# A change to a kernel

A Trainium2 kernel in raw Bass. Each change is traced through the code before it is run; then its result is given, and at the end why.

## The inputs

From the reference program:

~~~python
kernel_name = 'mk_lm_tower_d1_tok_ids256_r4_24edc1'
~~~

The reference program's inputs, by name, type and shape:

~~~text
x: int32 [64, 128]
fside_BS_t: float32 [64, 128]
L0_tok_weight: float32 [64, 256]
L0_attn_Wq: float32 [64, 512]
L0_attn_Wk: float32 [64, 512]
L0_attn_Wv: float32 [64, 512]
L0_attn_Wo: float32 [512, 64]
L0_ffn_router_w1: float32 [64, 32]
L0_ffn_router_b1: float32 [32]
L0_ffn_router_w2: float32 [32, 6]
L0_ffn_router_b2: float32 [6]
L0_ffn_expert_w1: float32 [6, 64, 64]
L0_ffn_expert_b1: float32 [6, 64]
L0_ffn_expert_w2: float32 [6, 64, 64]
L0_ffn_expert_b2: float32 [6, 64]
L0_ffn_expert_w3: float32 [6, 64, 64]
L0_ffn_expert_b3: float32 [6, 64]
~~~

## The kernel

This version passes the check below. Parts that the changes do not touch are left out, as marked.

~~~python
from contextlib import ExitStack
import concourse.bass as bass
from concourse import mybir
F32 = mybir.dt.float32
F32R = mybir.dt.float32r
BF16 = mybir.dt.bfloat16
I32 = mybir.dt.int32
ALU = mybir.AluOpType
ACT = mybir.ActivationFunctionType
AX = mybir.AxisListType
P = 128
D = 64
HEADS = 8
NV = 256
VK = NV // P
NB = 64
S = 128
E = 6
PAIRS = E // 2
EPS = 1e-5
SCALE = float(D) ** 0.5
CG = 8
NG = NV // CG
FB = 16
NF = D // FB
UG = 8
UNITS = NF * NG // UG
UPF = NG // UG
GS_RING, G2_RING, BD_RING = 3, 4, 3
UH = UG // 2
NC = 16
BH = NB // 2
HEAD_ORDER = (0, 2, 4, 6, 1, 3, 5, 7)
T_BANKS = (2, 3, 4, 0)
BANK_ORDER = (0, 2, 1, 3)
QT = 4
TB = 8
STEPS = NB // TB
TOK = TB * S
HT = TOK // 2
RT = 15
LAG = 2
RING = 4
H_RING = 5
C_ID, C_IOTA, C_MASK, C_SEL, C_BM, C_TIE, C_CA, C_CB, C_END = (
    0, 128, 130, 138, 138 + 192, 334, 370, 370 + NC, 370 + 2 * NC)
A_BITS, B_BITS = 0x33, 0xCC
def home(r, m):
    return 4 * (m // 2) + 2 * r + m % 2
def build(nc, x_flat, x_t, consts, tab, wk, wqt, wvt, wo, rw1, rb1, rw2, rb2,
          w1, b1, w2, b2, w3, b3, out):
    vo_dram = nc.dram_tensor("vo_scratch", (NV, HEADS, D), F32, kind="Internal").ap()
    gate_dram = nc.dram_tensor("gate_scratch", (RING, E, TOK), F32, kind="Internal").ap()
    ids_dram = nc.dram_tensor("ids_scratch", (1, NB * S), BF16, kind="Internal").ap()
    with ExitStack() as ctx:
        def sem(name):
            return ctx.enter_context(nc.semaphore(name))
        def sb(name, shape, dt=F32, where=ctx):
            return where.enter_context(nc.sbuf_tensor(name, shape, dt))
        PS = ctx.enter_context(nc.psum_tensor("PS", [P, 8, 512], F32))
        cst = sb("cst", [P, C_END])
        ident = cst[:, C_ID:C_ID + P]
        table = sb("table", [P, VK, D])
        xt_i = sb("xt_i", [P, NB], I32)
        Htab = sb("Htab", [P, VK, NB, D])
        Hmid, Hlo = sb("Hmid", [P, VK, NB, D], BF16), sb("Hlo", [P, VK, NB, D], BF16)
        rb1_s = sb("rb1_s", [P, 1])
        rb2_s = sb("rb2_s", [P, E])
        R1 = sb("R1", [P, D // 2])
        R2 = sb("R2", [P, 4 * E])
        W1s = sb("W1s", [P, E * D])
        b1_s, nb2_s = sb("b1_s", [P, 2, PAIRS]), sb("nb2_s", [P, PAIRS])
        W2s = sb("W2s", [P, PAIRS, 2, D])
        W3s = sb("W3s", [P, PAIRS, D])
        BB = sb("BB", [D, 2, D], F32R)
        mhalf = sb("mhalf", [P, TB])
        xb = [sb(f"xb{i}", [P, TOK], BF16) for i in range(2)]
        att = ExitStack()
        A = sb("A", [P, NG // 2, NV], F32, att)
        VOr = sb("VOr", [P, NG // 2, D], F32, att)
        BD = [sb(f"BD{i}", [P, UH, QT, FB], F32, att) for i in range(BD_RING)]
# ... lines 82 to 84 left out
        b3f = sb("b3f", [D, D], F32, att)
        b3hi, b3lo = sb("b3hi", [D, D], F32R, att), sb("b3lo", [D, D], F32, att)
        b3t = sb("b3t", [D, 2, D], F32, att)
        selb2 = sb("selb2", [P, PAIRS, D], F32, att)
        lnt = sb("lnt", [P, 6, VK], F32, att)
        nT = sb("nT", [P, NV], F32, att)
        cnt = sb("cnt", [P, VK, NB], F32, att)
        Gs = [sb(f"Gs{i}", [P, QT, 2 * NV], F32, att) for i in range(GS_RING)]
        O1 = [sb(f"O1{i}", [P, 512], F32, att) for i in range(2)]
        rem = sb("rem", [P, VK, NB, FB], F32, att)
        G2 = [sb(f"G2{i}", [P, FB, NV], F32, att) for i in range(2)]
        setup = ExitStack()
        xc0 = sb("xc0", [P, VK, D], F32, setup)
        sq0 = sb("sq0", [P, VK, D], F32, setup)
        nn0 = sb("nn0", [P, VK, 2, D], F32, setup)
        wk_s = sb("wk_s", [P, 4, P], F32, setup)
        wqt_s = sb("wqt_s", [P, 4, P], F32, setup)
        wvt_s = sb("wvt_s", [P, 4, D], F32, setup)
        wo_s = sb("wo_s", [P, HEADS, D], F32, setup)
        WVO = sb("WVO", [P, HEADS, D], F32, setup)
        VOs = sb("VOs", [P, VK, HEADS * D], F32, setup)
        kT = sb("kT", [P, 4, NV], F32, setup)
        TS = sb("TS", [P, NG, CG, HEADS], F32, setup)
        xa, xc_ = sb("xa", [P, NB], I32, setup), sb("xc_", [P, NB], I32, setup)
        OHa, OHb = sb("OHa", [P, NB, NC], BF16, setup), sb("OHb", [P, NB, NC], BF16, setup)
        cnt_l = sb("cnt_l", [D, NC, BH], F32, setup)
        setup.close()
        G2 += [sb(f"G2{i}", [P, FB, NV], F32, att) for i in range(2, G2_RING)]
        att.close()
        OH = [sb(f"OH{i}", [P, VK, TOK], BF16) for i in range(2)]
        rem_s = [sb(f"rem_s{i}", [P, VK, TB, FB]) for i in range(2)]
        H2 = [sb(f"H2{i}", [P, TB, D]) for i in range(H_RING)]
        xc = sb("xc", [P, TB, D])
        sq = sb("sq", [P, TB, D])
        nrm = sb("nrm", [P, TB // 2, 2, D])
        st = sb("st", [P, 4, TB])
        X2 = [sb(f"X2{i}", [P, HT]) for i in range(RING)]
        RH = sb("RH", [P, TOK // 4])
        lg = sb("lg", [P, TB, E])
        lead, beats = sb("lead", [P, TB, E, E]), sb("beats", [P, TB, E, E])
        rank = sb("rank", [P, TB, E])
        ex, second, g1, both = (sb(n, [P, TB, E]) for n in ("ex", "second", "g1", "both"))
        gate = sb("gate", [P, TB, E])
        rt = sb("rt", [P, 8, TB])
        GT = [sb(f"GT{i}", [TB * E, P]) for i in range(2)]
        WB = [sb(f"WB{i}", [P, PAIRS, TOK]) for i in range(RING)]
        GG = [sb(f"GG{i}", [D, HT]) for i in range(RING)]
        GP = sb("GP", [D, HT], F32R)
        H1 = [sb(f"H1{q}", [P, TOK]) for q in range(PAIRS)]
        H2g = [sb(f"H2g{q}", [P, TOK]) for q in range(PAIRS)]
        OT = sb("OT", [P, HT])
        Y = [sb(f"Y{i}", [P, TB, D]) for i in range(2)]
# ... lines 137 to 144 left out
        vo_st, vo_ld = [sem(f"vo_st{k}") for k in range(VK)], [sem(f"vo_ld{k}") for k in range(VK)]
        oh_ready, cnt_ps, cnt_sb, cnt_ld = sem("oh_ready"), sem("cnt_ps"), sem("cnt_sb"), sem("cnt_ld")
        lg_ps, a_ready = sem("lg_ps"), sem("a_ready")
        bias_ps, sel_dve, bias_dve = sem("bias_ps"), sem("sel_dve"), sem("bias_dve")
        bd_ready, g_ps, gs_act, gs_dve = (sem(n) for n in ("bd_ready", "g_ps", "gs_act", "gs_dve"))
        sent = [[sem(f"sent{i}{j}") for j in range(4)] for i in range(GS_RING)]
        o_ps, o_sb, ot_ps, h_tab = (sem(n) for n in ("o_ps", "o_sb", "ot_ps", "h_tab"))
        x_ld = [sem(f"x_ld{i}") for i in range(2)]
        oh_b, h_ps, h_sb = sem("oh_b"), sem("h_ps"), sem("h_sb")
        rem_ok, mid_ok, lo_ok, cut_dve, cut_pool = (sem(n) for n in ("rem_ok", "mid_ok", "lo_ok", "cut_dve", "cut_pool"))
        ln_dve, ln_act, ln_pool = sem("ln_dve"), sem("ln_act"), sem("ln_pool")
        x_ps, x_sb, rh_ps, rh_sb = (sem(n) for n in ("x_ps", "x_sb", "rh_ps", "rh_sb"))
        rl_ps, rt_dve, ex_act, gate_ready, gt_ps, gt_sb = (sem(n) for n in (
            "rl_ps", "rt_dve", "ex_act", "gate_ready", "gt_ps", "gt_sb"))
        gate_st = [sem(f"gate_st{i}") for i in range(2)]
        wb_ld = [[sem(f"wb_ld{i}{q}") for q in range(PAIRS)] for i in range(RING)]
        gg_ld = [sem(f"gg_ld{i}") for i in range(RING)]
        gg_zero, gp_hi, gp_ready = sem("gg_zero"), sem("gp_hi"), sem("gp_ready")
        l1_ps, h1_sb, l2_ps, h2_sb, l3_ps, ot_sb, y_ps, y_sb = (sem(n) for n in (
            "l1_ps", "h1_sb", "l2_ps", "h2_sb", "l3_ps", "ot_sb", "y_ps", "y_sb"))
        y_st = [sem(f"y_st{i}") for i in range(2)]
        B_G, B_LG, B_O, B_OT = 0, 4, 4, 6
        B_H, B_X, B_L1, B_L2, B_Y = 0, 1, 3, 5, 7
        def x_load(eng, i):
            eng.dma_start(xb[i % 2][:], ids_dram[:, i * TOK:(i + 1) * TOK].broadcast_to([P, TOK]))\
               .then_inc(x_ld[i % 2], 16)
        def send_unit(eng, n):
            half = n // 2
            if half == 2 and n % 2 == 0:
                eng.wait_ge(cnt_ld, 32)
            if half >= G2_RING and n % 2 == 0:
                eng.wait_ge(o_ps, 4 * ((half - G2_RING) // 2 + 1))
            for m in BANK_ORDER:
                eng.wait_ge(gs_dve if m >= 2 else gs_act, 2 * n + m % 2 + 1)
                first = home(n % 2, m)
                eng.dma_start(G2[half % G2_RING][first::8, :, :],
                              Gs[n % GS_RING][:, m, :]).then_inc(sent[n % GS_RING][m], 16)
        def bank_sent(eng, n, m):
            eng.wait_ge(sent[n % GS_RING][m], 16 * (n // GS_RING + 1))
        def part_of(tab, i):
            return tab[:, :, i * TB:(i + 1) * TB, :].rearrange("p k b f -> p k (b f)")
        def upper(ap):
            return ap.bitcast(BF16).rearrange("p k b (f two) -> p k b f two", two=2)[:, :, :, :, 1]
        def last_of(ap, i):
            return ap[:, :, i * TB:(i + 1) * TB, (NF - 1) * FB:]
        def two_banks(b):
            return PS[:, b:b + 2, :].rearrange("p b n -> p (b n)")
        def l2_bank(q):
            return B_X if q == 2 else B_L2
        def contraction_after(n):
            fg, r = divmod(n, UPF)
            if fg == 0 or r < 2:
                return ()
            m = 4 * (fg - 1) + 2 * (r - 2)
            return (m, m + 1)
        def o_bank(m):
            return B_O + m % 2 if m < 4 * NF - 2 else B_G + m % 2
        def over(ap, n):
            return ap.unsqueeze(2).broadcast_to([ap.shape[0], ap.shape[1], n])
        def head_pair(ap, b):
            h = HEAD_ORDER[2 * b]
            return ap[:, :, :, h:h + 3:2].rearrange("p g c h -> p h g c")
        block = ctx.enter_context(nc.Block())
        @block.sync
        def _(sp):
            sp.dma_start(table[:], tab.rearrange("(k p) d -> p k d", p=P)).then_inc(ld_tab, 16)
            sp.dma_start(cst[:], consts).then_inc(ld_c, 16)
            for u in range(2):
                sp.dma_start(wk_s[u * D:(u + 1) * D], wk.rearrange("d (q m) -> d q m", m=P)).then_inc(ld_k, 16)
# ... lines 214 to 229 left out
            sp.wait_ge(cnt_sb, 2)
            for u in range(2):
                sp.dma_start(cnt[:, :, u * BH:(u + 1) * BH],
                             cnt_l[32 * u:32 * u + NC].rearrange("a (n k) b -> a n k b", k=VK)).then_inc(cnt_ld, 16)
            sp.wait_ge(ids_st, 16)
            x_load(sp, 0)
            x_load(sp, 1)
            sp.wait_ge(oh_b, VK)
            x_load(sp, 2)
            sp.wait_ge(oh_b, VK * 2)
            x_load(sp, 3)
            for i in range(STEPS + LAG):
                if i < STEPS:
                    if i + 4 < STEPS:
                        sp.wait_ge(oh_b, VK * (i + 3))
                        x_load(sp, i + 4)
                    sp.wait_ge(gt_sb, i + 1)
                    if i >= RING:
                        for q in range(PAIRS):
                            sp.wait_ge(wb_ld[i % RING][q], 32 * (i // RING))
                        sp.wait_ge(gg_ld[i % RING], 128 * (i // RING))
                    sp.dma_start(gate_dram[i % RING].rearrange("e (t k) -> t e k", k=S),
                                 GT[i % 2][:]).then_inc(gate_st[i % 2], 16)
                    sp.wait_ge(gate_st[i % 2], 16 * (i // 2 + 1))
                    if i >= RING:
                        sp.wait_ge(h2_sb, PAIRS * (i - RING + 1))
                        sp.wait_ge(gp_ready, i - RING + 1)
                    for q in range(PAIRS):
                        for e in range(2):
# ... lines 259 to 269 left out
                if i >= LAG:
                    s = i - LAG
                    sp.wait_ge(y_sb, s + 1)
                    sp.dma_start(out[s * TB:(s + 1) * TB].rearrange("t p f -> p t f"),
                                 Y[s % 2][:]).then_inc(y_st[s % 2], 16)
            for i in range(2):
                sp.wait_ge(y_st[i], 16 * (STEPS // 2))
        @block.gpsimd
        def _(pool):
            pool.memset(mhalf[:], -0.5).then_inc(const_ready, 1)
            for u in range(2):
                pool.dma_start(W2s[u * D:(u + 1) * D].rearrange("h q e f -> h (q e) f"),
                               w2.rearrange("e h f -> h e f")).then_inc(ld_w2, 16)
            pool.wait_ge(ln0, 4)
            pool.tensor_scalar(lnt[:, 2, :], lnt[:, 1, :], 1.0 / D, EPS, ALU.mult, ALU.add).then_inc(ln0_pool, 1)
            pool.wait_ge(ln0_pool, 1)
            pool.wait_ge(const_ready, 1)
            pool.tensor_tensor(lnt[:, 3, :], lnt[:, 2, :], mhalf[:, 0:VK], ALU.pow).then_inc(ln0_pool, 1)
            for n in range(UNITS):
                send_unit(pool, n)
            pool.wait_ge(o_ps, NF * 4)
            pool.wait_ge(h_tab, NF * 4 * VK)
            for i in range(RING):
                pool.memset(GG[i][:], 0.0).then_inc(gg_zero, 1)
            def cut(i):
                pool.tensor_tensor(rem_s[1][:], last_of(Htab[:], i), last_of(upper(Htab[:]), i), ALU.subtract)\
                    .then_inc(cut_pool, 1)
                pool.wait_ge(cut_pool, 3 * i - 2)
                pool.tensor_copy(last_of(Hmid[:], i), rem_s[1][:]).then_inc(cut_pool, 1)
                pool.wait_ge(cut_pool, 3 * i - 1)
                pool.tensor_tensor(last_of(Hlo[:], i), rem_s[1][:], last_of(Hmid[:], i), ALU.subtract)\
                    .then_inc(cut_pool, 1)
            def normalise(i):
                pool.wait_ge(ln_dve, 4 * i + 3)
                pool.wait_ge(cut_pool, 3 * min(i + 1, STEPS - 1))
                if i - 2 >= LAG:
                    pool.wait_ge(gp_ready, i - 1 - LAG)
                pool.tensor_scalar(st[:, 2, :], st[:, 1, :], EPS, None, ALU.add).then_inc(ln_pool, 1)
                pool.wait_ge(ln_pool, 2 * i + 1)
                pool.tensor_tensor(st[:, 3, :], st[:, 2, :], mhalf[:], ALU.pow).then_inc(ln_pool, 1)
            pool.wait_ge(gg_zero, RING)
            cut(1)
            normalise(0)
            pool.wait_ge(ln_pool, 2)
            cut(2)
            for i in range(STEPS + LAG):
                s = i - LAG
                if i + 1 < STEPS:
                    normalise(i + 1)
                if s >= 0:
                    pool.wait_ge(gp_hi, s + 1)
                    if i + 1 < STEPS:
                        pool.wait_ge(ln_pool, 2 * (i + 2))
                    elif s >= 1:
                        pool.wait_ge(gp_ready, s)
                    pool.tensor_tensor(GP[32:D], GG[s % RING][32:D], GP[32:D].bitcast(F32), ALU.subtract)\
                        .then_inc(gp_ready, 1)
                if i + 3 < STEPS:
                    if s >= 0:
                        pool.wait_ge(gp_ready, s + 1)
                    else:
                        pool.wait_ge(ln_pool, 2 * (i + 2))
                    cut(i + 3)
        @block.scalar
        def _(act):
            act.dma_start(xt_i[:], x_t).then_inc(ld_x, 16)
            act.dma_start(ids_i[:], x_flat.rearrange("o (b s) -> (o b) s", s=S)).then_inc(ld_ids, 16)
            act.dma_start(wvt_s[:], wvt.rearrange("(q p) d -> p q d", p=P)).then_inc(ld_v, 16)
            act.dma_start(wo_s[:], wo.rearrange("p (h o) -> p h o", o=D)).then_inc(ld_o, 16)
            act.dma_start(b1_s[:], b1).then_inc(ld_b, 16)
            act.dma_start(b2_s[:], b2).then_inc(ld_b, 16)
            act.dma_start(b3_s[:], b3).then_inc(ld_b, 16)
            act.dma_start(W3s[:], w3.rearrange("(q p) o -> p q o", p=P)).then_inc(ld_w3, 16)
            act.wait_ge(nT_ps, 1)
            act.activation(nT[:], PS[:, 6, 0:NV], ACT.Copy).then_inc(nT_sb, 1)
            act.wait_ge(wvo_ps, 1)
            for odd in range(2):
                act.activation(WVO[:, odd::2, :], PS[:, 5 + 2 * odd, 0:4 * D].rearrange("p (h o) -> p h o", o=D),
                               ACT.Copy).then_inc(wvo_sb, 1)
            for k in range(VK):
                act.wait_ge(vo_ps, k + 1)
                act.activation(VOs[:, k, :], PS[:, 6 + k, :], ACT.Copy).then_inc(vo_sb, 1)
            for b, n in ((0, 1), (1, 3)):
                act.wait_ge(t_ps, n)
# ... lines 354 to 360 left out
            def o_evac(m):
                act.wait_ge(o_ps, m + 1)
                if m >= 2:
                    act.wait_ge(ot_ps, m - 1)
                act.activation(O1[m % 2][:], PS[:, o_bank(m), :], ACT.Relu).then_inc(o_sb, 1)
            def middle(q, k):
                act.wait_ge(rem_ok, VK * q + k + 1)
                act.activation(Hmid[:, k, :, q * FB:(q + 1) * FB], rem[:, k], ACT.Copy).then_inc(mid_ok, 1)
            for n in range(UNITS):
                for j in (0, 1):
                    if n >= GS_RING:
                        bank_sent(act, n - GS_RING, j)
                    act.wait_ge(g_ps, QT * n + BANK_ORDER.index(j) + 1)
                    act.activation(Gs[n % GS_RING][:, j, :], PS[:, B_G + j, :], ACT.Copy).then_inc(gs_act, 1)
                if n % UPF in (1, 2) and n > 2 * UPF:
                    middle(n // UPF - 2, n % UPF - 1)
# ... lines 377 to 382 left out
            def relu1(s, q):
                act.wait_ge(l1_ps, PAIRS * s + q + 1)
                if s >= 1:
                    act.wait_ge(l2_ps, PAIRS * (s - 1) + q + 1)
                for u in range(2):
                    ins = act.activation(H1[q][:, u * HT:(u + 1) * HT], PS[:, B_L1 + u, :], ACT.Relu,
                                         bias=b1_s[:, u, q:q + 1])
                ins.then_inc(h1_sb, 1)
            def take_h(i):
                act.wait_ge(h_ps, i + 1)
                if i >= H_RING:
                    act.wait_ge(y_sb, i - H_RING + 1)
                act.activation(H2[i % H_RING][:].rearrange("p t f -> p (t f)"), PS[:, B_H, :], ACT.Copy)\
                   .then_inc(h_sb, 1)
            def gates_hi(s):
                act.wait_ge(gg_ld[s % RING], 128 * (s // RING + 1))
                if s >= 1:
                    act.wait_ge(l3_ps, s)
                act.activation(GP[:], GG[s % RING][:], ACT.Copy).then_inc(gp_hi, 1)
            def squares(i):
                act.wait_ge(ln_dve, 4 * i + 2)
                act.activation(sq[:], xc[:], ACT.Square, scale=1.0 / SCALE).then_inc(ln_act, 1)
            def rows_out(i):
                act.wait_ge(x_ps, i + 1)
                if i >= RING:
                    act.wait_ge(l1_ps, PAIRS * (i - RING + 1))
                act.activation(X2[i % RING][:], PS[:, B_X, :], ACT.Copy).then_inc(x_sb, 1)
            act.wait_ge(ld_b, 48)
            act.wait_ge(ld_r, 64)
# ... lines 412 to 415 left out
            for i in range(STEPS + LAG):
# ... lines 417 to 428 left out
                    act.wait_ge(rt_dve, RT * i + 4)
                    act.activation(ex[:], ex[:], ACT.Exp).then_inc(ex_act, 1)
                if b:
                    relu1(s, 2)
                if a:
                    act.wait_ge(rt_dve, RT * i + 11)
                    act.activation(rt[:, 5, :], rt[:, 4, :], ACT.Exp).then_inc(ex_act, 1)
                if 0 <= s + 1 < STEPS:
                    relu1(s + 1, 0)
                if i + 2 < STEPS:
                    take_h(i + 2)
                if ahead:
                    rows_out(i + 1)
                if b:
                    act.wait_ge(l3_ps, s + 1)
                    act.activation(OT[:], PS[:, B_Y, :], ACT.Copy).then_inc(ot_sb, 1)
                if a:
                    act.wait_ge(gt_ps, i + 1)
                    if i >= 2:
                        act.wait_ge(gate_st[i % 2], 16 * (i // 2))
                    act.activation(GT[i % 2][:], PS[0:TB * E, B_L2, 0:P], ACT.Copy).then_inc(gt_sb, 1)
        @block.tensor
        def _(pe):
# ... lines 452 to 502 left out
            def counts():
                pe.wait_ge(oh_ready, 2)
                pe.wait_ge(a_ready, 3)
                for b in range(BH):
                    for u in range(2):
                        ins = pe.matmul(PS[32 * u:32 * u + NC, 5, b * NC:(b + 1) * NC], OHa[:, u * BH + b, :],
                                        OHb[:, u * BH + b, :], start=True, stop=True)
                ins.then_inc(cnt_ps, 1)
            def bias():
                pe.wait_ge(sel_dve, 1)
                pe.wait_ge(ld_w3, 16)
                pe.wait_ge(a_ready, 4)
                for q in range(PAIRS):
                    ins = pe.matmul(PS[0:D, 6, 0:D], selb2[:, q, :], W3s[:, q, :], start=(q == 0), stop=(q == 2))
                ins.then_inc(bias_ps, 1)
            def unit(n):
# ... lines 519 to 522 left out
                for w in range(2):
                    for x in range(UH):
                        for i in BANK_ORDER:
                            if n >= 1 and w == 0 and x == 0:
                                pe.wait_ge(gs_dve if i >= 2 else gs_act, 2 * (n - 1) + i % 2 + 1)
                            rows = slice(32 * i, 32 * i + 32)
                            ins = pe.matmul(PS[32 * x:32 * x + 32, B_G + i, w * NV:(w + 1) * NV],
# ... lines 530 to 555 left out
            def turn(m):
                pe.wait_ge(o_sb, m + 1)
                if m >= 2:
                    pe.wait_ge(h_tab, VK * (m - 1))
                for x in range(4):
                    ins = pe.transpose(PS[:, B_OT + m % 2, x * P:(x + 1) * P], O1[m % 2][:, x * P:(x + 1) * P], ident)
                ins.then_inc(ot_ps, 1)
# ... lines 563 to 581 left out
            def gather(i):
                pe.wait_ge(oh_b, VK * (i + 1))
                if i == 0:
                    pe.wait_ge(lo_ok, VK * (NF - 1))
                    pe.wait_ge(h_tab, NF * 4 * VK)
                    pe.wait_ge(cut_dve, 3)
                else:
                    pe.wait_ge(cut_pool, 3 * i)
                if i >= 1:
                    pe.wait_ge(h_sb, i)
                high = upper(Htab[:])[:, :, i * TB:(i + 1) * TB].rearrange("p k b f -> p k (b f)")
                parts = (high, part_of(Hmid, i), part_of(Hlo, i))
                for t in range(TB):
                    for k in range(VK):
                        for x, part in enumerate(parts):
                            ins = pe.matmul(PS[:, B_H, t * D:(t + 1) * D], OH[i % 2][:, k, t * S:(t + 1) * S],
                                            part[:, k, t * D:(t + 1) * D], start=(k == 0 and x == 0),
                                            stop=(k == 1 and x == 2))
                ins.then_inc(h_ps, 1)
            def turn_rows(i):
                pe.wait_ge(ln_dve, 4 * i + 4)
                if i > LAG:
                    pe.wait_ge(h2_sb, PAIRS * (i - LAG))
                for j in range(TB // 2):
                    ins = pe.transpose(PS[:, B_X, j * P:(j + 1) * P], nrm[:, j].rearrange("p u d -> p (u d)"), ident)
                ins.then_inc(x_ps, 1)
            def hidden(i):
                pe.wait_ge(x_sb, i + 1)
                if i == 0:
                    pe.wait_ge(ld_r, 64)
                if i >= 1:
                    pe.wait_ge(rh_sb, i)
                for j in range(4):
                    rows = slice(j // 2 * D, j // 2 * D + D)
                    ins = pe.matmul(PS[32 * j:32 * j + 32, B_X + 1, 0:TOK // 4], R1[rows, :],
                                    X2[i % RING][rows, j % 2 * (HT // 2):(j % 2 + 1) * (HT // 2)],
                                    start=True, stop=True, skip_group_check=True)
                ins.then_inc(rh_ps, 1)
            def router(i):
                pe.wait_ge(rh_sb, i + 1)
                if i > LAG:
                    pe.wait_ge(y_sb, i - LAG)
                elif i >= 1:
                    pe.wait_ge(rt_dve, RT * (i - 1) + 1)
                for c in range(2):
                    ins = pe.matmul(PS[:, B_Y, c * 4 * E:(c + 1) * 4 * E], RH[:, c * P:(c + 1) * P], R2[:],
                                    start=True, stop=True)
                ins.then_inc(rl_ps, 1)
            def turn_gates(i):
                pe.wait_ge(gate_ready, i + 1)
                if i >= 1:
                    pe.wait_ge(gt_sb, i)
                if i >= LAG:
                    pe.wait_ge(h2_sb, PAIRS * (i - LAG + 1))
                pe.transpose(PS[0:TB * E, B_L2, 0:P], gate[:].rearrange("p t e -> p (t e)"), ident)\
                  .then_inc(gt_ps, 1)
            def layer1(s, q):
                if PAIRS * s + q >= 1:
                    pe.wait_ge(h1_sb, PAIRS * s + q)
                if s == 0 and q == 0:
                    pe.wait_ge(ld_w1, 16)
                for u in range(2):
                    rows = slice(u * D, (u + 1) * D)
                    ins = pe.matmul(PS[:, B_L1 + u, :], W1s[rows, q * P:(q + 1) * P], X2[s % RING][rows, :],
                                    start=True, stop=True)
                ins.then_inc(l1_ps, 1)
            def layer2(s, q):
                pe.wait_ge(h1_sb, PAIRS * s + q + 1)
                if s == 0 and q == 0:
                    pe.wait_ge(ld_w2, 32)
                if q == 0:
                    pe.wait_ge(gt_sb, min(s + LAG, STEPS))
                if q == 2:
                    pe.wait_ge(rh_sb, min(s + LAG + 1, STEPS))
                elif PAIRS * s + q >= 1:
                    pe.wait_ge(h2_sb, PAIRS * s + q)
                for u, e in ((0, 0), (0, 1), (1, 1), (1, 0)):
                    rows = slice((u ^ e) * D, (u ^ e) * D + D)
                    ins = pe.matmul(PS[e * D:(e + 1) * D, l2_bank(q) + u, :], W2s[rows, q, e, :],
                                    H1[q][rows, u * HT:(u + 1) * HT], start=True, stop=True, skip_group_check=True)
                ins.then_inc(l2_ps, 1)
            def layer3(s, q):
                pe.wait_ge(h2_sb, PAIRS * s + q + 1)
                if q == 0:
                    if s >= 1:
                        pe.wait_ge(y_sb, s)
                    if s + LAG < STEPS:
                        pe.wait_ge(rt_dve, RT * (s + LAG) + 1)
                for u in range(2):
                    ins = pe.matmul(PS[u * D:(u + 1) * D, B_Y, :], W3s[:, q, :], H2g[q][:, u * HT:(u + 1) * HT],
                                    start=(q == 0), stop=False, skip_group_check=True)
                if q == PAIRS - 1:
                    pe.wait_ge(gp_ready, s + 1)
                    ins = pe.matmul(PS[:, B_Y, :], BB[:].rearrange("p u o -> p (u o)"), GP[:], start=False, stop=True,
                                    skip_group_check=True)
                    ins.then_inc(l3_ps, 1)
            def turn_out(s):
                pe.wait_ge(ot_sb, s + 1)
                for j in range(4):
                    ins = pe.transpose(PS[:, B_Y, j * P:(j + 1) * P], OT[:, j * P:(j + 1) * P], ident)
                ins.then_inc(y_ps, 1)
            gather(0)
            gather(1)
            turn_rows(0)
            hidden(0)
            for i in range(STEPS + LAG):
                a, b, s, ahead = i < STEPS, i >= LAG, i - LAG, i + 1 < STEPS
                if b:
                    layer1(s, 1)
                    layer2(s, 0)
                if a:
                    router(i)
                if i + 2 < STEPS:
                    gather(i + 2)
                if b:
                    layer1(s, 2)
                    layer2(s, 1)
                    layer3(s, 0)
                    layer2(s, 2)
                if 0 <= s + 1 < STEPS:
                    layer1(s + 1, 0)
                if b:
# ... lines 704 to 715 left out
        def _(dve):
            dve.wait_ge(ld_tab, 16)
            dve.tensor_reduce(lnt[:, 0, :], table[:], AX.X, ALU.add).then_inc(ln0, 1)
            dve.wait_ge(ln0, 1)
            dve.scalar_tensor_tensor(out=xc0[:], in0=lnt[:, 0, :].unsqueeze(2).broadcast_to([P, VK, D]),
                                     scalar=-1.0 / D, in1=table[:], op0=ALU.mult, op1=ALU.add).then_inc(ln0, 1)
            dve.wait_ge(ln0, 2)
            dve.tensor_tensor(sq0[:], xc0[:], xc0[:], ALU.mult).then_inc(ln0, 1)
            dve.wait_ge(ln0, 3)
            dve.tensor_reduce(lnt[:, 1, :], sq0[:], AX.X, ALU.add).then_inc(ln0, 1)
            dve.wait_ge(ld_c, 16)
            dve.wait_ge(ld_x, 16)
            dve.tensor_scalar(xa[:], xt_i[:], A_BITS, None, ALU.bitwise_and).then_inc(x_bits, 1)
            dve.tensor_scalar(xc_[:], xt_i[:], B_BITS, None, ALU.bitwise_and).then_inc(x_bits, 1)
            for n, (oh, bits, at) in enumerate(((OHa, xa, C_CA), (OHb, xc_, C_CB))):
                dve.wait_ge(x_bits, n + 1)
                dve.tensor_tensor(oh[:], bits[:].unsqueeze(2).broadcast_to([P, NB, NC]),
                                  cst[:, at:at + NC].unsqueeze(1).broadcast_to([P, NB, NC]), ALU.is_equal)\
                   .then_inc(oh_ready, 1)
            dve.wait_ge(ld_ids, 16)
            dve.tensor_copy(ids_b[:], ids_i[:]).then_inc(ids_ok, 1)
            dve.wait_ge(ln0_pool, 2)
            for u in range(2):
                dve.tensor_tensor(nn0[:, :, u, :], xc0[:], lnt[:, 3, :].unsqueeze(2).broadcast_to([P, VK, D]),
                                  ALU.mult).then_inc(ln0, 1)
            dve.wait_ge(ld_b, 48)
            for q in range(PAIRS):
                ins = dve.tensor_scalar(selb2[:, q, :], cst[:, C_SEL + q * D:C_SEL + (q + 1) * D], b2_s[:, q:q + 1],
                                        None, ALU.mult)
            ins.then_inc(sel_dve, 1)
            dve.tensor_scalar(nb2_s[:], b2_s[:], -1.0, None, ALU.mult).then_inc(sel_dve, 1)
            for b in range(2):
                dve.wait_ge(k_ps, b + 1)
                dve.tensor_copy(kT[:, b::2, :], PS[:, b, :].rearrange("p (q c) -> p q c", c=NV)).then_inc(k_sb, 1)
            for b, n in ((2, 2), (3, 4)):
                dve.wait_ge(t_ps, n)
                dve.tensor_copy(head_pair(TS[:], b),
                                PS[:, T_BANKS[b], :].rearrange("p (h g c) -> p h g c", h=2, c=CG)).then_inc(t_dve, 1)
            def bd(n):
                fg, r = divmod(n, UPF)
                if fg == 0 and r % 2 == 0:
                    dve.wait_ge(vo_ld[r // 2], 32)
                if n >= BD_RING:
                    dve.wait_ge(g_ps, QT * (n - BD_RING + 1))
                vo = VOr[:, r * UH:(r + 1) * UH, fg * FB:(fg + 1) * FB]
                dve.tensor_tensor(BD[n % BD_RING][:], vo.unsqueeze(2).broadcast_to([P, UH, QT, FB]),
                                  cst[:, C_MASK:C_MASK + QT].unsqueeze(1).unsqueeze(3).broadcast_to([P, UH, QT, FB]),
                                  ALU.mult).then_inc(bd_ready, 1)
            def counts_out():
                dve.wait_ge(cnt_ps, 1)
                for u in range(2):
                    dve.tensor_copy(cnt_l[32 * u:32 * u + NC],
                                    PS[32 * u:32 * u + NC, 5, :].rearrange("a (b n) -> a n b", n=NC)).then_inc(cnt_sb, 1)
            def table_rows(m):
                fg, j = divmod(m, 4)
                dve.wait_ge(ot_ps, m + 1)
                for k in range(VK):
                    o = Htab[:, k].rearrange("p b (f2 u f) -> p f2 u f b", u=2, f=FB // 2)[:, fg, :, 2 * j:2 * j + 2, :]
                    e = table[:, k].rearrange("p (f2 u f) -> p f2 u f", u=2, f=FB // 2)[:, fg, :, 2 * j:2 * j + 2]
                    src = PS[:, B_OT + m % 2, :].rearrange("p (f k u b) -> p k u f b", k=VK, u=2, b=NB)[:, k]
                    dve.tensor_tensor(o, src, e.unsqueeze(3).broadcast_to([P, 2, 2, NB]), ALU.add).then_inc(h_tab, 1)
            def mixture_weights(n):
                if n == 0:
                    dve.wait_ge(bias_ps, 1)
                    dve.tensor_tensor(b3f[:], PS[0:D, 6, 0:D], b3_s[:], ALU.add).then_inc(bias_dve, 1)
                    dve.wait_ge(bias_dve, 1)
                    dve.tensor_copy(b3hi[:], b3f[:]).then_inc(bias_dve, 1)
                if n == 1:
                    dve.wait_ge(bias_dve, 2)
                    dve.tensor_tensor(b3lo[:], b3f[:], b3hi[:].bitcast(F32), ALU.subtract).then_inc(bias_dve, 1)
                    for u in range(2):
                        dve.tensor_scalar(b3t[:, u, :], b3hi[:].bitcast(F32), cst[0:D, C_BM + u:C_BM + u + 1], None,
                                          ALU.mult).then_inc(bias_dve, 1)
                if n == 2:
                    dve.wait_ge(bias_dve, 5)
                    for u in range(2):
                        dve.scalar_tensor_tensor(out=BB[:, u, :], in0=b3lo[:],
                                                 scalar=cst[0:D, C_BM + 2 + u:C_BM + 3 + u], in1=b3t[:, u, :],
                                                 op0=ALU.mult, op1=ALU.add).then_inc(bias_dve, 1)
            def remainder(q, k):
                f = slice(q * FB, (q + 1) * FB)
                dve.wait_ge(h_tab, VK * 4 * (q + 1))
                if q >= 1:
                    dve.wait_ge(lo_ok, VK * (q - 1) + k + 1)
                dve.tensor_tensor(rem[:, k], Htab[:, k, :, f], upper(Htab[:])[:, k, :, f], ALU.subtract)\
                   .then_inc(rem_ok, 1)
            def low(q, k):
                f = slice(q * FB, (q + 1) * FB)
                dve.wait_ge(mid_ok, VK * q + k + 1)
                dve.tensor_tensor(Hlo[:, k, :, f], rem[:, k], Hmid[:, k, :, f], ALU.subtract).then_inc(lo_ok, 1)
            bd(0)
            bd(1)
            for n in range(UNITS):
                for j in (2, 3):
# ... lines 810 to 825 left out
                for m in contraction_after(n):
                    if m % 4:
                        table_rows(m - 1)
            def one_hot_ids(i):
                dve.wait_ge(x_ld[i % 2], 16 * (i // 2 + 1))
                if i >= 2:
                    dve.wait_ge(h_ps, i - 1)
                for k in range(VK):
                    dve.tensor_scalar(OH[i % 2][:, k, :], xb[i % 2][:], cst[:, C_IOTA + k:C_IOTA + k + 1], None,
                                      ALU.is_equal).then_inc(oh_b, 1)
            table_rows(4 * (NF - 1) - 1)
            for k in range(VK):
# ... lines 838 to 842 left out
            for m in range(4 * (NF - 1), 4 * NF):
                table_rows(m)
            def cut():
                dve.wait_ge(h_tab, NF * 4 * VK)
                dve.tensor_tensor(rem_s[0][:], last_of(Htab[:], 0), last_of(upper(Htab[:]), 0), ALU.subtract)\
                   .then_inc(cut_dve, 1)
                dve.wait_ge(cut_dve, 1)
                dve.tensor_copy(last_of(Hmid[:], 0), rem_s[0][:]).then_inc(cut_dve, 1)
                dve.wait_ge(cut_dve, 2)
                dve.tensor_tensor(last_of(Hlo[:], 0), rem_s[0][:], last_of(Hmid[:], 0), ALU.subtract)\
                   .then_inc(cut_dve, 1)
            def centre(i):
                dve.wait_ge(h_sb, i + 1)
                dve.tensor_reduce(st[:, 0, :], H2[i % H_RING][:], AX.X, ALU.add).then_inc(ln_dve, 1)
                dve.wait_ge(ln_dve, 4 * i + 1)
                dve.scalar_tensor_tensor(out=xc[:], in0=over(st[:, 0, :], D), scalar=-1.0 / D,
                                         in1=H2[i % H_RING][:], op0=ALU.mult, op1=ALU.add).then_inc(ln_dve, 1)
            def variance(i):
                dve.wait_ge(ln_act, i + 1)
                dve.tensor_reduce(st[:, 1, :], sq[:], AX.X, ALU.add).then_inc(ln_dve, 1)
            def normalise(i):
                dve.wait_ge(ln_pool, 2 * i + 2)
                if i >= 1:
                    dve.wait_ge(x_ps, i)
                dve.tensor_tensor(nrm[:].rearrange("p j u d -> p u j d"), xc[:].rearrange("p (u j) d -> p u j d", u=2),
                                  over(st[:, 3, :], D).rearrange("p (u j) d -> p u j d", u=2), ALU.mult)\
                   .then_inc(ln_dve, 1)
            def gate2(s, q):
                dve.wait_ge(l2_ps, PAIRS * s + q + 1)
                dve.wait_ge(wb_ld[s % RING][q], 32 * (s // RING + 1))
                if s >= 1 and q == 0:
                    dve.wait_ge(l3_ps, s)
                dve.scalar_tensor_tensor(out=H2g[q][:], in0=two_banks(l2_bank(q)), scalar=nb2_s[:, q:q + 1],
                                         in1=WB[s % RING][:, q, :], op0=ALU.max, op1=ALU.mult).then_inc(h2_sb, 1)
            def count_it(ins):
                ins.then_inc(rt_dve, 1)
            def then(ins, n):
                ins.then_inc(rt_dve, 1)
                dve.wait_ge(rt_dve, n)
# ... lines 882 to 896 left out
            def two_best(i):
                n = RT * i
                dve.wait_ge(ex_act, 2 * i + 1)
                dve.wait_ge(rt_dve, n + 6)
                count_it(dve.scalar_tensor_tensor(out=second[:], in0=rank[:], scalar=1.0, in1=ex[:],
                                                  op0=ALU.is_equal, op1=ALU.mult))
                then(dve.tensor_reduce(rt[:, 1, :], ex[:], AX.X, ALU.add), n + 8)
                count_it(dve.tensor_reduce(rt[:, 3, :], second[:], AX.X, ALU.add))
                then(dve.reciprocal(rt[:, 2, :], rt[:, 1, :]), n + 10)
                count_it(dve.scalar_tensor_tensor(out=rt[:, 4, :], in0=rt[:, 3, :], scalar=-1.0, in1=rt[:, 2, :],
                                                  op0=ALU.add, op1=ALU.mult))
            def gates(i):
                n = RT * i
                dve.wait_ge(ex_act, 2 * i + 2)
                count_it(dve.scalar_tensor_tensor(out=g1[:], in0=rank[:], scalar=1.0, in1=over(rt[:, 5, :], E),
                                                  op0=ALU.is_equal, op1=ALU.mult))
                then(dve.tensor_scalar(rt[:, 6, :], rt[:, 5, :], 1.0, None, ALU.add), n + 13)
                count_it(dve.reciprocal(rt[:, 7, :], rt[:, 6, :]))
                then(dve.scalar_tensor_tensor(out=both[:], in0=rank[:], scalar=0.0, in1=g1[:],
                                              op0=ALU.is_equal, op1=ALU.add), n + 15)
                if i >= 1:
                    dve.wait_ge(gt_ps, i)
                dve.tensor_tensor(gate[:], both[:], over(rt[:, 7, :], E), ALU.mult).then_inc(gate_ready, 1)
            def result(s):
                dve.wait_ge(y_ps, s + 1)
                if s >= 2:
                    dve.wait_ge(y_st[s % 2], 16 * (s // 2))
                dve.tensor_tensor(Y[s % 2][:].rearrange("p (u j) o -> p u j o", u=2),
                                  PS[:, B_Y, :].rearrange("p (j u o) -> p u j o", u=2, o=D),
                                  H2[s % H_RING][:].rearrange("p (u j) o -> p u j o", u=2), ALU.add).then_inc(y_sb, 1)
            cut()
            dve.wait_ge(sel_dve, 2)
            centre(0)
            variance(0)
            normalise(0)
            one_hot_ids(2)
            centre(1)
            for i in range(STEPS + LAG):
                a, b, s, ahead = i < STEPS, i >= LAG, i - LAG, i + 1 < STEPS
# ... lines 936 to 946 left out
                    two_best(i)
                if b:
                    gate2(s, 2)
                else:
                    normalise(i + 1)
                if a:
                    gates(i)
                if i + 2 < STEPS:
                    centre(i + 2)
                if i + 3 < STEPS:
                    one_hot_ids(i + 3)
                if b:
                    result(s)
_NAMES = ("x_flat", "x_t", "consts", "tab", "wk", "wqt", "wvt", "wo", "rw1", "rb1", "rw2", "rb2",
          "w1", "b1", "w2", "b2", "w3", "b3")
def shape_constants():
    import numpy as np
    c = np.zeros((P, C_END), np.float32)
    p = np.arange(P)
    c[:, C_ID:C_ID + P] = np.eye(P)
# ... lines 967 to 970 left out
        for u in range(2):
            for z in range(2):
                for e in range(E):
                    row = 32 * w + 12 * u + 6 * z + e
                    c[(e % 2) * D:(e % 2 + 1) * D, C_SEL + (e // 2) * D + row] = 1
                    c[row, C_BM + 2 * z + u] = 1
    for e in range(E):
        for f in range(E):
            c[:, C_TIE + e * E + f] = 0.0 if f < e else 1.2e-38 if f > e else 3e38
    for k in range(VK):
        for r in range(2):
            for m in range(QT):
                for i in range(4 * QT):
                    at, token = home(r, m) + 8 * i, k * P + (r * UG + 2 * (i // QT) + m // 2) * CG + m % 2 * QT + i % QT
                    c[:, C_CA + at // 8] = token & A_BITS
                    c[:, C_CB + at % 8 * VK + k] = token & B_BITS
    return c
def kernel(x, fside_BS_t, L0_tok_weight, L0_attn_Wq, L0_attn_Wk, L0_attn_Wv, L0_attn_Wo,
           L0_ffn_router_w1, L0_ffn_router_b1, L0_ffn_router_w2, L0_ffn_router_b2,
# ... lines 990 to 1008 left out
    arrays = {
# ... lines 1010 to 1017 left out
        "rw1": np.tile(np.asarray(L0_ffn_router_w1), (2, 1)),
        "rb1": np.tile(np.asarray(L0_ffn_router_b1), 4).reshape(P, 1),
# ... lines 1020 to 1030 left out
    for name in _NAMES:
        arrays[name] = np.ascontiguousarray(arrays[name])
        args.append(nc.dram_tensor(name, arrays[name].shape, mybir.dt.from_np(arrays[name].dtype),
                                   kind="ExternalInput").ap())
    out = nc.dram_tensor("h_out", (NB, S, D), F32, kind="ExternalOutput").ap()
# ... lines 1036 to 1039 left out
~~~

## The check

Each version is built for the chip and then run in the instruction-level simulator with its race detector on. The run must end, and the outputs must be finite and agree with the reference within bounds. A version can fail by a data race, a semaphore race, a deadlock, NaN or inf, wrong values, a read of memory that it has not written, or a refusal by the build. The simulator fills memory that was never written with NaN and refuses most reads of bytes that still belong to an earlier tile.

## Change 1, to the kernel above

~~~diff
--- before.py
+++ after.py
@@ -5,6 +5,7 @@
 F32R = mybir.dt.float32r
 BF16 = mybir.dt.bfloat16
 I32 = mybir.dt.int32
+U32 = mybir.dt.uint32
 ALU = mybir.AluOpType
 ACT = mybir.ActivationFunctionType
 AX = mybir.AxisListType
@@ -41,9 +42,11 @@
 RT = 15
 LAG = 2
 RING = 4
-H_RING = 5
-C_ID, C_IOTA, C_MASK, C_SEL, C_BM, C_TIE, C_CA, C_CB, C_END = (
-    0, 128, 130, 138, 138 + 192, 334, 370, 370 + NC, 370 + 2 * NC)
+ON_PE = 3
+NBP = ON_PE * TB
+NBD = NB - NBP
+C_ID, C_IOTA, C_MASK, C_SEL, C_BM, C_TIE, C_CA, C_CB, C_ROW, C_END = (
+    0, 128, 130, 138, 138 + 192, 334, 370, 370 + NC, 370 + 2 * NC, 370 + 2 * NC + NBD)
 A_BITS, B_BITS = 0x33, 0xCC
 def home(r, m):
     return 4 * (m // 2) + 2 * r + m % 2
@@ -51,6 +54,7 @@
           w1, b1, w2, b2, w3, b3, out):
     vo_dram = nc.dram_tensor("vo_scratch", (NV, HEADS, D), F32, kind="Internal").ap()
     gate_dram = nc.dram_tensor("gate_scratch", (RING, E, TOK), F32, kind="Internal").ap()
+    h_dram = nc.dram_tensor("h_scratch", (NV * NBD, D), F32, kind="Internal").ap()
     ids_dram = nc.dram_tensor("ids_scratch", (1, NB * S), BF16, kind="Internal").ap()
     with ExitStack() as ctx:
         def sem(name):
@@ -63,7 +67,8 @@
         table = sb("table", [P, VK, D])
         xt_i = sb("xt_i", [P, NB], I32)
         Htab = sb("Htab", [P, VK, NB, D])
-        Hmid, Hlo = sb("Hmid", [P, VK, NB, D], BF16), sb("Hlo", [P, VK, NB, D], BF16)
+        Hmid, Hlo = sb("Hmid", [P, VK, NBP, D], BF16), sb("Hlo", [P, VK, NBP, D], BF16)
+        row_of = sb("row_of", [P, NBD], U32)
         rb1_s = sb("rb1_s", [P, 1])
         rb2_s = sb("rb2_s", [P, E])
         R1 = sb("R1", [P, D // 2])
@@ -91,7 +96,7 @@
         cnt = sb("cnt", [P, VK, NB], F32, att)
         Gs = [sb(f"Gs{i}", [P, QT, 2 * NV], F32, att) for i in range(GS_RING)]
         O1 = [sb(f"O1{i}", [P, 512], F32, att) for i in range(2)]
-        rem = sb("rem", [P, VK, NB, FB], F32, att)
+        rem = sb("rem", [P, VK, NBP, FB], F32, att)
         G2 = [sb(f"G2{i}", [P, FB, NV], F32, att) for i in range(2)]
         setup = ExitStack()
         xc0 = sb("xc0", [P, VK, D], F32, setup)
@@ -113,7 +118,7 @@
         att.close()
         OH = [sb(f"OH{i}", [P, VK, TOK], BF16) for i in range(2)]
         rem_s = [sb(f"rem_s{i}", [P, VK, TB, FB]) for i in range(2)]
-        H2 = [sb(f"H2{i}", [P, TB, D]) for i in range(H_RING)]
+        H2 = [sb(f"H2{i}", [P, TB, D]) for i in range(STEPS)]
         xc = sb("xc", [P, TB, D])
         sq = sb("sq", [P, TB, D])
         nrm = sb("nrm", [P, TB // 2, 2, D])
@@ -151,6 +156,8 @@
         o_ps, o_sb, ot_ps, h_tab = (sem(n) for n in ("o_ps", "o_sb", "ot_ps", "h_tab"))
         x_ld = [sem(f"x_ld{i}") for i in range(2)]
         oh_b, h_ps, h_sb = sem("oh_b"), sem("h_ps"), sem("h_sb")
+        rows_ok, h_st = sem("rows_ok"), sem("h_st")
+        h_ld = {i: sem(f"h_ld{i}") for i in range(ON_PE, STEPS)}
         rem_ok, mid_ok, lo_ok, cut_dve, cut_pool = (sem(n) for n in ("rem_ok", "mid_ok", "lo_ok", "cut_dve", "cut_pool"))
         ln_dve, ln_act, ln_pool = sem("ln_dve"), sem("ln_act"), sem("ln_pool")
         x_ps, x_sb, rh_ps, rh_sb = (sem(n) for n in ("x_ps", "x_sb", "rh_ps", "rh_sb"))
@@ -236,13 +243,12 @@
             x_load(sp, 1)
             sp.wait_ge(oh_b, VK)
             x_load(sp, 2)
-            sp.wait_ge(oh_b, VK * 2)
-            x_load(sp, 3)
+            sp.wait_ge(h_tab, NF * 4 * VK)
+            for k in range(VK):
+                sp.dma_start(h_dram[k * P * NBD:(k + 1) * P * NBD].rearrange("(p b) f -> p (b f)", b=NBD),
+                             Htab[:, k, NBP:, :].rearrange("p b f -> p (b f)")).then_inc(h_st, 16)
             for i in range(STEPS + LAG):
                 if i < STEPS:
-                    if i + 4 < STEPS:
-                        sp.wait_ge(oh_b, VK * (i + 3))
-                        x_load(sp, i + 4)
                     sp.wait_ge(gt_sb, i + 1)
                     if i >= RING:
                         for q in range(PAIRS):
@@ -301,12 +307,22 @@
                     .then_inc(cut_pool, 1)
             def normalise(i):
                 pool.wait_ge(ln_dve, 4 * i + 3)
-                pool.wait_ge(cut_pool, 3 * min(i + 1, STEPS - 1))
+                pool.wait_ge(cut_pool, 3 * min(i + 1, ON_PE - 1))
+                if ON_PE <= i + 1 < STEPS:
+                    pool.wait_ge(h_ld[i + 1], 16 * TB)
                 if i - 2 >= LAG:
                     pool.wait_ge(gp_ready, i - 1 - LAG)
                 pool.tensor_scalar(st[:, 2, :], st[:, 1, :], EPS, None, ALU.add).then_inc(ln_pool, 1)
                 pool.wait_ge(ln_pool, 2 * i + 1)
                 pool.tensor_tensor(st[:, 3, :], st[:, 2, :], mhalf[:], ALU.pow).then_inc(ln_pool, 1)
+            def fetch(i):
+                if i == ON_PE:
+                    pool.wait_ge(rows_ok, 1)
+                    pool.wait_ge(h_st, 16 * VK)
+                for t in range(TB):
+                    pool.indirect_dma_start(H2[i][:, t, :], None, h_dram,
+                                            bass.IndirectOffsetOnAxis(row_of[:, i * TB - NBP + t:i * TB - NBP + t + 1], 0))\
+                        .then_inc(h_ld[i], 16)
             pool.wait_ge(gg_zero, RING)
             cut(1)
             normalise(0)
@@ -324,12 +340,8 @@
                         pool.wait_ge(gp_ready, s)
                     pool.tensor_tensor(GP[32:D], GG[s % RING][32:D], GP[32:D].bitcast(F32), ALU.subtract)\
                         .then_inc(gp_ready, 1)
-                if i + 3 < STEPS:
-                    if s >= 0:
-                        pool.wait_ge(gp_ready, s + 1)
-                    else:
-                        pool.wait_ge(ln_pool, 2 * (i + 2))
-                    cut(i + 3)
+                if ON_PE <= i + 3 < STEPS:
+                    fetch(i + 3)
         @block.scalar
         def _(act):
             act.dma_start(xt_i[:], x_t).then_inc(ld_x, 16)
@@ -390,9 +402,7 @@
                 ins.then_inc(h1_sb, 1)
             def take_h(i):
                 act.wait_ge(h_ps, i + 1)
-                if i >= H_RING:
-                    act.wait_ge(y_sb, i - H_RING + 1)
-                act.activation(H2[i % H_RING][:].rearrange("p t f -> p (t f)"), PS[:, B_H, :], ACT.Copy)\
+                act.activation(H2[i][:].rearrange("p t f -> p (t f)"), PS[:, B_H, :], ACT.Copy)\
                    .then_inc(h_sb, 1)
             def gates_hi(s):
                 act.wait_ge(gg_ld[s % RING], 128 * (s // RING + 1))
@@ -435,7 +445,7 @@
                     act.activation(rt[:, 5, :], rt[:, 4, :], ACT.Exp).then_inc(ex_act, 1)
                 if 0 <= s + 1 < STEPS:
                     relu1(s + 1, 0)
-                if i + 2 < STEPS:
+                if i + 2 < ON_PE:
                     take_h(i + 2)
                 if ahead:
                     rows_out(i + 1)
@@ -691,7 +701,7 @@
                     layer2(s, 0)
                 if a:
                     router(i)
-                if i + 2 < STEPS:
+                if i + 2 < ON_PE:
                     gather(i + 2)
                 if b:
                     layer1(s, 2)
@@ -732,6 +742,8 @@
                 dve.tensor_tensor(oh[:], bits[:].unsqueeze(2).broadcast_to([P, NB, NC]),
                                   cst[:, at:at + NC].unsqueeze(1).broadcast_to([P, NB, NC]), ALU.is_equal)\
                    .then_inc(oh_ready, 1)
+            dve.scalar_tensor_tensor(out=row_of[:], in0=xt_i[:, NBP:], scalar=float(NBD), in1=cst[:, C_ROW:C_ROW + NBD],
+                                     op0=ALU.mult, op1=ALU.add).then_inc(rows_ok, 1)
             dve.wait_ge(ld_ids, 16)
             dve.tensor_copy(ids_b[:], ids_i[:]).then_inc(ids_ok, 1)
             dve.wait_ge(ln0_pool, 2)
@@ -797,7 +809,7 @@
                 dve.wait_ge(h_tab, VK * 4 * (q + 1))
                 if q >= 1:
                     dve.wait_ge(lo_ok, VK * (q - 1) + k + 1)
-                dve.tensor_tensor(rem[:, k], Htab[:, k, :, f], upper(Htab[:])[:, k, :, f], ALU.subtract)\
+                dve.tensor_tensor(rem[:, k], Htab[:, k, :NBP, f], upper(Htab[:])[:, k, :NBP, f], ALU.subtract)\
                    .then_inc(rem_ok, 1)
             def low(q, k):
                 f = slice(q * FB, (q + 1) * FB)
@@ -852,11 +864,14 @@
                 dve.tensor_tensor(last_of(Hlo[:], 0), rem_s[0][:], last_of(Hmid[:], 0), ALU.subtract)\
                    .then_inc(cut_dve, 1)
             def centre(i):
-                dve.wait_ge(h_sb, i + 1)
-                dve.tensor_reduce(st[:, 0, :], H2[i % H_RING][:], AX.X, ALU.add).then_inc(ln_dve, 1)
+                if i < ON_PE:
+                    dve.wait_ge(h_sb, i + 1)
+                else:
+                    dve.wait_ge(h_ld[i], 16 * TB)
+                dve.tensor_reduce(st[:, 0, :], H2[i][:], AX.X, ALU.add).then_inc(ln_dve, 1)
                 dve.wait_ge(ln_dve, 4 * i + 1)
                 dve.scalar_tensor_tensor(out=xc[:], in0=over(st[:, 0, :], D), scalar=-1.0 / D,
-                                         in1=H2[i % H_RING][:], op0=ALU.mult, op1=ALU.add).then_inc(ln_dve, 1)
+                                         in1=H2[i][:], op0=ALU.mult, op1=ALU.add).then_inc(ln_dve, 1)
             def variance(i):
                 dve.wait_ge(ln_act, i + 1)
                 dve.tensor_reduce(st[:, 1, :], sq[:], AX.X, ALU.add).then_inc(ln_dve, 1)
@@ -923,7 +938,7 @@
                     dve.wait_ge(y_st[s % 2], 16 * (s // 2))
                 dve.tensor_tensor(Y[s % 2][:].rearrange("p (u j) o -> p u j o", u=2),
                                   PS[:, B_Y, :].rearrange("p (j u o) -> p u j o", u=2, o=D),
-                                  H2[s % H_RING][:].rearrange("p (u j) o -> p u j o", u=2), ALU.add).then_inc(y_sb, 1)
+                                  H2[s][:].rearrange("p (u j) o -> p u j o", u=2), ALU.add).then_inc(y_sb, 1)
             cut()
             dve.wait_ge(sel_dve, 2)
             centre(0)
@@ -953,8 +968,6 @@
                     gates(i)
                 if i + 2 < STEPS:
                     centre(i + 2)
-                if i + 3 < STEPS:
-                    one_hot_ids(i + 3)
                 if b:
                     result(s)
 _NAMES = ("x_flat", "x_t", "consts", "tab", "wk", "wqt", "wvt", "wo", "rw1", "rb1", "rw2", "rb2",
@@ -977,6 +990,7 @@
     for e in range(E):
         for f in range(E):
             c[:, C_TIE + e * E + f] = 0.0 if f < e else 1.2e-38 if f > e else 3e38
+    c[:, C_ROW:C_ROW + NBD] = np.arange(NBD)
     for k in range(VK):
         for r in range(2):
             for m in range(QT):
~~~

### Trace

**Step 1. The diff in order.**
- `U32`, `ON_PE=3`, `NBP=24`, `NBD=40` and `C_ROW` are new. `H_RING` goes, and `cst` grows by 40 columns.
- `h_dram` is new, with 10240 rows of 64 fp32.
- `Hmid` and `Hlo` shrink from 64 to 24 batches. `row_of` [128, 40] uint32 is new.
- `rem` shrinks to 24 batches, and `H2` becomes 8 buffers.
- Semaphores `rows_ok`, `h_st` and `h_ld[3..7]` are new.
- SP drops x_loads 3 to 7 and stores part of `Htab` to `h_dram`.
- Pool's `normalise` waits change. `fetch` replaces `cut(i+3)` and its waits.
- ACT runs `take_h` and PE runs `gather` only for 0 to 2.
- DVE computes `row_of`, narrows `remainder`, has `centre` wait on `h_ld`, reads `H2[s]` in `result`, and drops `one_hot_ids(i+3)`.
- The host fills `C_ROW` with `arange(NBD)`.

**Step 2. Row numbers.** Is `row_of` the row that the store filled? The store sends `Htab[p,k,24+j]` to row `k*5120 + p*40 + j`, which is `(128k+p)*40 + j`. The load of `table` uses `(k p) d -> p k d`, so the token is 128k+p. `row_of` is `xt_i[:, 24+j]*40 + j`. Fetch column `i*8-24+t` is 0 for i=3, t=0 (batch 24) and 39 for i=7, t=7 (batch 63). The largest row is 255*40+39 = 10239, inside 10240. It is far below 2^24, so the DVE's fp32 arithmetic is exact on it. `xt_i` has the sequence position on partitions: `OHa[:, batch, :]` contracts over it, and `out` is stored as `t p f`. The values agree, and fp32 rows are copied unrounded.

**Step 3. The operands of that op.** `in0` is int32 and `in1` fp32, both in SBUF from partition 0, so the different-quadrant case of the Vector page does not arise. `ld_c` and `ld_x` are waited for earlier in the same stream, so both inputs are written. The uint32 output takes integral values. `xt_i` and `row_of` sit in the outer context and are not overlaid. Pool waits `rows_ok >= 1` before its first offset read.

**Step 4. Store, then gather.** SP waits `h_tab >= NF*4*VK` = 32; `table_rows` runs for m=0..15 with two increments each, so that is the last write of `Htab`. The two stores raise `h_st` to 32, and `fetch(3)` waits `16*VK` = 32. The Trainium skill's DMA page says only the full count means the data has landed, and that a shared semaphore misleads at partial counts. Here the full sum of both is awaited, likewise 8*16 = 128 on each `h_ld[i]`. No partial wait exists. The gathers are issued by GpSimd, where that page puts indirect DMAs, into [128,64] slices of SBUF. Every row of `h_dram` is written.

**Step 5. Are the overlaid bytes free when the gathers write H2?** After `att.close()`, offsets from the att base are OH 0–8 KiB, rem_s 8–10 and H2 10–26. `A` held 0–16, `VOr` 16–20 and `BD` 20–23, followed by the hidden names and the bias, selb2 and lnt buffers. `VOr` is read by DVE's `bd`, ahead of the last `table_rows`. `BD` is read by the unit matmuls, which lead through `gs_*`, `sent`, `o_ps` and `ot_ps` to `h_tab`. `selb2` ends at `bias_ps`, awaited by DVE; b3 work is earlier DVE work. Fetch follows `h_tab` through `h_st`. SP waited `ids_st` before the x_loads, so that store has ended too. The deciding lines of unit and contract are partly left out. The moved `GG` lies near 94–102 KiB, over G2, and its memset waits all of `o_ps` and `h_tab`.

**Step 6. Space.** Hmid and Hlo give back 20 KiB, against 6 KiB more H2 and 320 bytes of `cst` and `row_of`; `rem` also shrinks. Every phase falls.

**Step 7. Narrow tables.** `middle`, `remainder` and `low` all now see [128,24,16] per k. `gather(2)` takes batches 16–23, the last of Hmid. `cut(1)` and `cut(2)` touch 8–23. All shapes match.

**Step 8. Does a trimmed stream wait for work that no longer exists?** `oh_b` ends at 6: one_hot 0, 1 and 2, and `gather(2)` waits 6. SP's `x_load(2)` waits 2 and reuses xb[0] after one_hot 0. `h_ps` and `h_sb` end at 3; `centre(2)` waits `h_sb` 3. `cut_pool` ends at 6, and `normalise` caps at 3*min(i+1,2) = 6. The printed lines leave no higher wait on these.

**Step 9. Can the new waits close a cycle?** Pool trip 0 does `normalise(1)` and `fetch(3)`; trip 1 does `normalise(2)`, which waits `h_ld[3]`, already issued, then `fetch(4)`; trip 4 does `normalise(5)`, waiting `h_ld[6]` from trip 3, then `fetch(7)`. Trips 5 and 6 wait `h_ld[7]` and then nothing new. DVE's `centre(i+2)` at trip i needs the fetch of Pool trip i-1, which needs at most `gp_hi` for s=i-3. For i=5 that is s=2, whose gates come from step 2, not from `centre(7)`. The lag equals that of the removed cut and gather. SP reaches its gate loop once `h_tab` is full, and `h_tab` does not depend on that loop.

**Step 10. Orders lost on Pool with the cut waits.** At trip 0 the wait `ln_pool >= 4` is gone. `normalise(2)` still waits `ln_dve` 11, reached only after DVE's `normalise(1)` waited `ln_pool` 4, so overwriting `st[:,2]` is ordered. At trips 2 to 6, `ln_pool 2*(i+2)` remains ahead of the GP subtraction. The dropped `gp_ready >= s+1` is replaced next trip: `normalise(i+1)` waits `gp_ready` i-LAG, which is 1 at i=3; trips 7 to 9 have the `elif` wait. Increments on `gp_ready` stay in sequence.

**Step 11. Orders lost on PE, ACT and DVE.** Removing `gather` only frees bank 0. `turn_rows` is bounded by `hidden`'s `x_sb` wait and by `h2_sb`; `router` by `y_sb`. On ACT, `rows_out` waits `l1_ps`, `relu1` waits `l2_ps`, and OT is protected by PE's `y_sb` wait ahead of `l3_ps`. ACT's `y_sb` wait guarded only ring reuse of H2, and each step now owns a buffer. On DVE, xc is overwritten after `normalise(i+1)` and after `variance` waited `ln_act`. `result(s)` reads `H2[s]` after the same queue waited `h_ld[s]` in `centre`.

**Step 12. Weighing.** No fault was found. The riskiest new access is the gather from `h_dram` into overlaid `H2[3..7]`; `pool.wait_ge(h_st, 16 * VK)`, behind SP's full `h_tab` wait, closes it. Remaining doubt lies in the builder's acceptance of the indirect form and in hidden lines. The forecast is a pass.

Verdict before the run: it passes the check (chance of passing: 82 in 100).

### Result

The version failed with a data race.

~~~text
RaceCondition: Serialization hazard (Pool instruction with Q7 core 0 reading SBUF partitions 32-47 then Pool instruction with Q7 core 2 reading SBUF partitions 32-47): the earlier instruction is Pool instruction #109 and engine Pool is only synchronized with Pool instructions through #108 when the current instruction issues; two Q7 cores both reading, or both writing, the same 16 SBUF partitions at the same time can corrupt data and hang the Pool engine (seen on trn2 hardware). Make the Pool engine wait for the earlier instruction's completion before it issues the current one.
Earlier instruction:
I-499 :  PL TensorTensor wait:S[ln_pool]>=8 out=[dt.float32r@GP_set+16384:[[512, 32], [1, 512]]] in=[dt.float32@GG0_set+16384:[[512, 32], [1, 512]], dt.float32@GP_set+16384:[[512, 32], [1, 512]]] op=AluOpType.subtract  update:S[gp_ready]++1
Current instruction:
I-502 :  PL DMACopy out=[dt.float32@H25_set:[[512, 128], [1, 64]]] in=[dt.float32@h_scratch_set:[[64, 10240], [1, 64]], dt.uint32@row_of_set+16:[[40, 128], [1, 1]], R[Pool_last_index_500]] queue=qPoolDynamic mode=Copy oob_is_err=True cce_op=AluOpType.bypass single_packet=False ant_dge_precooked=False  update:S[h_ld5]+=16
~~~

## Trying a fix

The message pairs Pool's `GP[32:D]` subtraction (I-499, waiting `ln_pool` 8) with a gather into `H2[5]` (I-502, offsets at `row_of` column 16). With i=2 and s=0, 2*(i+2) is 8 and 5*8-24 is 16, so this is trip 2's `fetch(5)`. The subtraction starts at partition 32, so its core 0 reads 32-47; the gather reads offsets from partition 0, so core 2 reads those same partitions. Pool is synchronized only through #108, and the subtraction is #109. The change set this off by dropping `gp_ready >= s + 1` along with `cut(i + 3)`. Step 10 found that wait replaced next trip, too late for this trip's gather. A repair must wait for the subtraction before `fetch`. Trips 3 and 4 share the slip, so the wait belongs in the loop.

~~~diff
--- before.py
+++ after.py
@@ -342,4 +342,6 @@
                         .then_inc(gp_ready, 1)
                 if ON_PE <= i + 3 < STEPS:
+                    if s >= 0:
+                        pool.wait_ge(gp_ready, s + 1)
                     fetch(i + 3)
         @block.scalar
~~~

At trips 2, 3 and 4 the wait reaches 1, 2 and 3, each raised by the subtraction just issued, so it adds no cycle. Trips 0 and 1 have only full-partition Pool work from partition 0 before the gather, with matching cores. In the other direction, `normalise(i + 1)` waits for the previous gather's full 128. No space or count changes. A later fault hidden by this early stop, or one in left-out lines, remains possible; a pass is likelier. Chance of passing: 80 in 100.

The patched version passed the check.

The pass confirms that waiting for the subtraction before `fetch(5)` to `fetch(7)` cures the fault; the patched version was not run on a chip. The wait names that one instruction and adds no further order. It gives up only the overlap of the subtraction with the gather that follows it, and keeps the whole change. The head of `fetch` would be another place for the wait.

## Why change 1 failed

Two Q7 cores may not both read, or both write, the same 16 SBUF partitions at the same time. The rule comes from the message, and cores are counted from an operand's start partition. Queue order on Pool does not keep them apart; a completion wait does.

The passing kernel had one ahead of `cut(i + 3)`, which the change removed with the cut.

The fault matters on a chip: the message says that such reads can corrupt data and hang the Pool engine, as seen on trn2 hardware.

The trace in hindsight. Step 10 went wrong. Its number is right: `normalise(4)` at i = 3 waits `gp_ready >= 1`. But that wait protects only what comes after it, and `fetch(5)` issues before it.

The step looked at reuse of `st` and `GP` and did not set the subtraction beside its new neighbour. Step 4 checked the gather's data, not which cores read `row_of`. Both start partitions were in printed lines.

The Trainium skill's GPSIMD page warns that consecutive Pool instructions are no barrier between cores. Its stated case is a read of bytes another core wrote.

The opposite direction was sound: a later subtraction is held off a gather by `pool.wait_ge(h_ld[i + 1], 16 * TB)` in `normalise`, which the patched version keeps. Step 9 has a slip without effect: of trips 5 and 6 only trip 5 waits `h_ld[7]`, because at trip 6 `normalise(7)` has `i + 1` equal to 8 and skips that wait. Among the other figures, the 20 KiB freed, row 10239 and `oh_b` at 6 hold.

To carry over. When a wait between two Pool instructions goes and a new Pool instruction takes the second one's place, compare the start partitions of their operands. Where different cores would read the same 16 partitions, or different cores would write them, look for a completion wait before the new one issues, not in the next trip.
